# A change to a kernel

A Trainium2 kernel in Tile for eight cores. Each change is traced through the code before it is run; then its result is given, and at the end why.

## The inputs

From the reference program:

~~~python
kernel_name = 'mk_perceiver_d1_seqx_r2_09b28c'
~~~

The reference program's inputs, by name, type and shape, before any split over the cores:

~~~text
x: bfloat16 [8, 128, 512]
ctx_1024: bfloat16 [8, 2048, 512]
L0_xattn_Wq: bfloat16 [512, 512]
L0_xattn_Wk: bfloat16 [512, 512]
L0_xattn_Wv: bfloat16 [512, 512]
L0_xattn_Wo: bfloat16 [512, 512]
L0_xattn_bo: bfloat16 [512]
L0_attn_wq: bfloat16 [512, 1024]
L0_attn_wk_down: bfloat16 [512, 64]
L0_attn_wv_down: bfloat16 [512, 64]
L0_attn_wk_up: bfloat16 [32, 128]
L0_attn_wv_up: bfloat16 [32, 128]
L0_attn_wo: bfloat16 [1024, 512]
L0_ffn_Wg: bfloat16 [512, 8]
L0_ffn_Wu: bfloat16 [8, 512, 1024]
L0_ffn_Wd: bfloat16 [8, 1024, 512]
L0_ffn_W1: bfloat16 [512, 1024]
L0_ffn_W2: bfloat16 [1024, 512]
~~~

## The kernel

This version passes the check below.

~~~python
from concourse import mybir
import concourse.bass as bass
from concourse import masks
from concourse.libnrt import PhysicalAddress
from concourse.replica_groups import get_dma_mask_from_physical, logical_to_physical_core_id
AF = mybir.ActivationFunctionType
ALU = mybir.AluOpType
AX = mybir.AxisListType
BF = mybir.dt.bfloat16
F32 = mybir.dt.float32
RANK = ("core_a", "core_b", "hbm")
def input_shard_spec():
    return {"x": (RANK, None, None), "ctx_1024": (RANK, None, None)}
def kernel(tc, ins, outs):
    nc = tc.nc
    out = outs[0]
    from contextlib import ExitStack
    with ExitStack() as es:
        cst = es.enter_context(tc.tile_pool(name="cst", bufs=1))
        wts = es.enter_context(tc.tile_pool(name="wts", bufs=1))
        wk = es.enter_context(tc.tile_pool(name="wk", bufs=2))
        pp = es.enter_context(tc.psum_pool(name="pp", bufs=1))
        class Banks:
            def __init__(self, ids):
                self.ids, self.i = ids, 0
            def tile(self, shape, dt, name=None):
                b = self.ids[self.i % len(self.ids)]
                self.i += 1
                return pp.tile(shape, dt, name=f"bank{b}")
        pm, ps = Banks([0, 1]), Banks([2, 3, 4, 5])
        x_bf = cst.tile([128, 512], BF, name="x_bf")
        def wload(name, key, k, n, eng=nc.sync, src=None):
            t = wts.tile([128, k, n], BF, name=name)
            s = ins[key][:, :] if src is None else src
            eng.dma_start(out=t[:], in_=s.rearrange("(k p) n -> p k n", p=128))
            return t
        exp_ = es.enter_context(tc.tile_pool(name="exp_", bufs=10))
        big = tc.tile_pool(name="big", bufs=1)
        bigp = big.__enter__()
        ctx = ins["ctx_1024"]
        ctxT = [None] * 4
        def load_ctx(c, parts=1):
            ctxT[c] = bigp.tile([128, 4, 512], BF, name="ctxT", bufs=4)
            w = 512 // parts
            for i in range(parts):
                nc.sync.dma_start_transpose(out=ctxT[c][:, :, i * w:(i + 1) * w],
                                            in_=ctx[0, c * 512 + i * w:c * 512 + (i + 1) * w, :])
        def wbig(name, key, eng, parts=1):
            t = bigp.tile([128, 4, 512], BF, name=name)
            w = 512 // parts
            for i in range(parts):
                eng.dma_start(out=t[:, :, i * w:(i + 1) * w],
                              in_=ins[key][:, i * w:(i + 1) * w].rearrange("(k p) n -> p k n", p=128))
            return t
        wk_t = wbig("wk_t", "L0_xattn_Wk", nc.scalar, 2)
        load_ctx(0, 2)
        nc.sync.dma_start(out=x_bf[:], in_=ins["x"].rearrange("o n d -> (o n) d"))
        wv_t = wbig("wv_t", "L0_xattn_Wv", nc.sync)
        wq_t = wbig("wq_t", "L0_xattn_Wq", nc.sync)
        for c in range(1, 4):
            load_ctx(c)
        seq = [("L0_ffn_W1", None, 4), ("L0_ffn_W2", None, 8)]
        for e in range(8):
            seq += [("L0_ffn_Wu", e, 4), ("L0_ffn_Wd", e, 8)]
        ffw = []
        def load_ffn(pool, tag, cnt):
            for _ in range(cnt):
                key, e, k = seq[len(ffw)]
                t = pool.tile([128, k, 4096 // k], BF, name=tag)
                src = ins[key][:, :] if e is None else ins[key][e]
                nc.sync.dma_start(out=t[:], in_=src.rearrange("(k p) n -> p k n", p=128))
                ffw.append(t)
        wo_t = wload("wo_t", "L0_xattn_Wo", 4, 512)
        bo_t = cst.tile([128, 512], BF, name="bo_t")
        nc.gpsimd.memset(bo_t[:], 0.0)
        sel0 = cst.tile([128, 128], BF, name="sel0")
        nc.gpsimd.memset(sel0[:], 0.0)
        nc.gpsimd.memset(sel0[0:1, :], 1.0)
        nc.sync.dma_start(out=bo_t[0:1, :], in_=ins["L0_xattn_bo"].rearrange("(o d) -> o d", o=1))
        awq_t = wload("awq_t", "L0_attn_wq", 4, 1024)
        dn_t = wts.tile([128, 4, 128], BF, name="dn_t")
        nc.sync.dma_start(out=dn_t[:, :, 0:64], in_=ins["L0_attn_wk_down"].rearrange("(k p) n -> p k n", p=128))
        nc.sync.dma_start(out=dn_t[:, :, 64:128], in_=ins["L0_attn_wv_down"].rearrange("(k p) n -> p k n", p=128))
        kup = wts.tile([128, 2, 128], BF, name="kup")
        vup = wts.tile([128, 2, 128], BF, name="vup")
        nc.gpsimd.memset(kup[:], 0.0)
        nc.gpsimd.memset(vup[:], 0.0)
        for g in range(2):
            nc.sync.dma_start(out=kup[g * 32:(g + 1) * 32, g, :], in_=ins["L0_attn_wk_up"][:, :])
            nc.sync.dma_start(out=vup[64 + g * 32:64 + (g + 1) * 32, g, :], in_=ins["L0_attn_wv_up"][:, :])
        awo_t = wload("awo_t", "L0_attn_wo", 8, 512)
        wg_t = wload("wg_t", "L0_ffn_Wg", 4, 8)
        load_ffn(exp_, "fw", 10)
        ident = cst.tile([128, 128], BF, name="ident")
        masks.make_identity(nc, ident[:])
        cmask = cst.tile([128, 4, 128], BF, name="cmask")
        nc.gpsimd.memset(cmask[:], 0.0)
        nc.gpsimd.affine_select(out=cmask[:], in_=cmask[:], pattern=[[0, 4], [1, 128]],
                                compare_op=ALU.is_ge, fill=-1e30, base=0, channel_multiplier=-1)
        nc.scalar.preload_act_table_set("natural_log_exp_and_others")
        zw = cst.tile([128, 512], BF, name="zw")
        nc.vector.memset(zw[:], 0.0)
        eps = cst.tile([128, 1], F32, name="eps")
        nc.vector.memset(eps[:], 1e-5)
        ones = cst.tile([128, 128], BF, name="ones")
        nc.vector.memset(ones[:], 1.0)
        iota = cst.tile([128, 256], F32, name="iota")
        nc.gpsimd.iota(iota[:], pattern=[[1, 256]], base=0, channel_multiplier=0,
                       allow_small_or_imprecise_dtypes=True)
        tri = cst.tile([128, 128], BF, name="tri")
        nc.gpsimd.memset(tri[:], 1.0)
        nc.gpsimd.affine_select(out=tri[:], in_=tri[:], pattern=[[1, 128]],
                                compare_op=ALU.is_gt, fill=0.0, base=0, channel_multiplier=-1)
        wz = pm.tile([128, 512], F32, name="mm")
        def warm(dst, rhs, n=1):
            for _ in range(n):
                nc.tensor.matmul(dst, zw[:, 0:128], rhs, start=True, stop=True, skip_group_check=True)
        warm(wz[:], zw[:], 8)
        def stats(srcs):
            st = wk.tile([128, 2, 6], F32, name="ln_st")
            for i, sr_ in enumerate(srcs):
                nc.vector.bn_stats(st[:, i, :], sr_)
            mv = wk.tile([128, 2], F32, name="ln_mv")
            nc.vector.bn_aggr(mv[:], st[:, 0:len(srcs), :].rearrange("p a b -> p (a b)"))
            lv = wk.tile([128, 1], F32, name="ln_lv")
            nc.scalar.activation(lv[:], mv[:, 1:2], AF.Ln, bias=eps[:])
            rs = wk.tile([128, 1], F32, name="ln_rs")
            nc.scalar.activation(rs[:], lv[:], AF.Exp, scale=-0.5)
            return mv, rs
        def norm_t(srcs, name):
            mv, rs = stats(srcs)
            xc = cst.tile([128, 512], BF, name=name + "c")
            nmean = wk.tile([128, 1], F32, name="nmean")
            nc.vector.tensor_scalar_mul(nmean[:], mv[:, 0:1], -1.0)
            nc.vector.tensor_scalar(out=xc[:, 0:256], in0=srcs[0], scalar1=mv[:, 0:1], scalar2=None, op0=ALU.subtract)
            nc.scalar.activation(xc[:, 256:512], srcs[1], AF.Identity, bias=nmean[:])
            dg = wk.tile([128, 128], BF, name="dg")
            nc.vector.tensor_scalar(out=dg[:], in0=ident[:], scalar1=rs[:], scalar2=None, op0=ALU.mult)
            o = cst.tile([128, 4, 128], BF, name=name + "T")
            for i in range(2):
                t = pm.tile([128, 2, 128], F32, name="mm")
                for j in range(2):
                    k = i * 2 + j
                    nc.tensor.matmul(t[:, j, :], xc[:, k * 128:(k + 1) * 128], dg[:], start=True, stop=True)
                if i == 0:
                    nc.scalar.copy(o[:, 0:2, :], t[:])
                else:
                    nc.vector.tensor_copy(o[:, 2:4, :], t[:])
            return xc, rs, o
        qT = cst.tile([128, 4, 128], BF, name="qT")
        mv0, rs0 = stats([x_bf[:]])
        xln = cst.tile([128, 512], BF, name="xln")
        nc.vector.tensor_scalar(out=xln[:], in0=x_bf[:], scalar1=mv0[:, 0:1], scalar2=rs0[:],
                                op0=ALU.subtract, op1=ALU.mult)
        xlnT = cst.tile([128, 4, 128], BF, name="xlnT")
        def xtrans():
            t = pm.tile([128, 4, 128], BF, name="mm")
            for k in range(4):
                nc.tensor.transpose(t[:, k, :], xln[:, k * 128:(k + 1) * 128], ident[:])
            nc.scalar.copy(xlnT[:], t[:])
        def qproj():
            for i in range(2):
                qp = ps.tile([128, 2, 128], F32, name="sp")
                for jj in range(2):
                    j = i * 2 + jj
                    for k in range(4):
                        nc.tensor.matmul(qp[:, jj, :], wq_t[:, k, j * 128:(j + 1) * 128], xlnT[:, k, :],
                                         start=(k == 0), stop=(k == 3))
                if i == 0:
                    nc.vector.tensor_copy(qT[:, 0:2, :], qp[:])
                else:
                    nc.scalar.copy(qT[:, 2:4, :], qp[:])
        oacc = [pp.tile([128, 4, 65], F32, name=f"bank{6 + i}") for i in range(2)]
        KTs, vas, pts = {}, {}, {}
        def kproj(c, js, parts=1):
            if c not in KTs:
                KTs[c] = bigp.tile([128, 4, 512], BF, name="KT", bufs=2)
            w = 512 // parts
            kps = [(pm if c else ps).tile([128, 512], F32, name="mm") for j in js]
            for i in range(parts):
                for j, kp in zip(js, kps):
                    for k in range(4):
                        nc.tensor.matmul(kp[:, i * w:(i + 1) * w], wk_t[:, k, j * 128:(j + 1) * 128],
                                         ctxT[c][:, k, i * w:(i + 1) * w], start=(k == 0), stop=(k == 3))
            for j, kp in zip(js, kps):
                if c == 0 and j in (1, 2):
                    nc.scalar.copy(KTs[c][:, j, :], kp[:])
                else:
                    nc.vector.tensor_copy(KTs[c][:, j, :], kp[:])
        def vproj(m):
            c, u = divmod(m, 4)
            if u == 0:
                vas[c] = bigp.tile([128, 4, 8, 65], BF, name="va", bufs=2)
                nc.gpsimd.memset(vas[c][:, :, :, 64:65], 1.0)
            vp = pm.tile([128, 8, 64], F32, name="mm")
            for k in range(4):
                nc.tensor.matmul(vp[:], ctxT[c][:, k, u * 128:(u + 1) * 128], wv_t[:, k, :],
                                 start=(k == 0), stop=(k == 3))
            if m in (0, 4):
                nc.scalar.copy(vas[c][:, u, :, 0:64], vp[:])
            else:
                nc.vector.tensor_copy(vas[c][:, u, :, 0:64], vp[:])
        def scores(ms):
            for m in ms:
                pts[m] = wk.tile([128, 2, 4, 128], BF, name="pt", bufs=4)
            sps = {m: [ps.tile([128, 4, 128], F32, name="sp") for _ in range(2)] for m in ms}
            for m in ms:
                c, u = divmod(m, 4)
                for j in range(4):
                    for par in range(2):
                        r = slice(par * 64, par * 64 + 64)
                        nc.tensor.matmul(sps[m][par][:, j, :], KTs[c][r, j, u * 128:(u + 1) * 128], qT[r, j, :],
                                         start=True, stop=True)
            for m in ms:
                for par in range(2):
                    nc.scalar.activation(pts[m][:, par], sps[m][par][:], AF.Exp, scale=0.125)
        def pv(m):
            c, u = divmod(m, 4)
            for h in range(8):
                nc.tensor.matmul(oacc[h // 4][:, h % 4, :], pts[m][:, h % 2, h // 2, :], vas[c][:, u, h, :],
                                 start=(m == 0 and h % 4 == 0), stop=(m == 15), skip_group_check=True)
        ET = mybir.EngineType
        region = tc.manual_schedule(engines={ET.PE})
        region.__enter__()
        kproj(0, [0, 1], 2)
        kproj(0, [2])
        kproj(0, [3])
        xtrans()
        vproj(0)
        vproj(1)
        qproj()
        vproj(2)
        vproj(3)
        K, V = (lambda c, j: lambda: kproj(c, [j])), (lambda m: lambda: vproj(m))
        work = [[K(1, 0), K(1, 1)], [K(1, 2), K(1, 3), V(4)],
                [V(5), K(2, 0), K(2, 1)], [V(6), K(2, 2), K(2, 3), V(7)],
                [V(8), K(3, 0), K(3, 1), V(9)], [V(10), K(3, 2), K(3, 3), V(11)],
                [V(12), V(13), V(14)], [V(15)]]
        for p in range(8):
            scores([2 * p, 2 * p + 1])
            for i, item in enumerate(work[p]):
                item()
                left = len(work[p]) - 1 - i
                if 0 < p < 7 and left < 2:
                    pv(2 * p - 1 - left)
            if p == 7:
                pv(12)
                pv(13)
        res = []
        for i in range(2):
            res.append(pp.tile([128, 256], F32, name=f"bank{i}"))
            nc.tensor.matmul(res[i][:], ident[:], x_bf[:, i * 256:i * 256 + 256], start=True, stop=False,
                             skip_group_check=True)
            nc.tensor.matmul(res[i][:], sel0[:], bo_t[:, i * 256:i * 256 + 256], start=False, stop=False,
                             skip_group_check=True)
            if i == 0:
                pv(14)
                pv(15)
        pm, ps = Banks([2, 3]), Banks([4, 5, 6, 7])
        big.__exit__(None, None, None)
        late_cm = tc.tile_pool(name="late", bufs=5, reuse_waits="tile")
        late = late_cm.__enter__()
        load_ffn(late, "fl", 5)
        region.__exit__(None, None, None)
        region = tc.manual_schedule(engines={ET.PE, ET.DVE, ET.Activation})
        region.__enter__()
        rs = wk.tile([128, 8, 1], F32, name="rs")
        on = cst.tile([128, 8, 64], BF, name="on")
        for i in range(2):
            hs = slice(i * 4, i * 4 + 4)
            nc.vector.reciprocal(rs[:, hs, :], oacc[i][:, :, 64:65])
            nc.vector.tensor_tensor(out=on[:, hs, :], in0=oacc[i][:, :, 0:64],
                                    in1=rs[:, hs, :].broadcast_to([128, 4, 64]), op=ALU.mult)
        H = [slice(0, 256), slice(256, 512)]
        onf = on[:].rearrange("p h d -> p (h d)")
        wz = pm.tile([128, 512], F32, name="mm")
        warm(wz[:], zw[:], 2)
        oT = cst.tile([128, 4, 128], BF, name="oT")
        for i in range(2):
            t = ps.tile([128, 2, 128], BF, name="sp")
            for j in range(2):
                k = i * 2 + j
                nc.tensor.transpose(t[:, j, :], onf[:, k * 128:(k + 1) * 128], ident[:])
            if i == 0:
                nc.scalar.copy(oT[:, 0:2, :], t[:])
            else:
                nc.vector.tensor_copy(oT[:, 2:4, :], t[:])
        for kk in range(2):
            for i in range(2):
                for k in (2 * kk, 2 * kk + 1):
                    nc.tensor.matmul(res[i][:], oT[:, k, :], wo_t[:, k, H[i]], start=False, stop=(k == 3),
                                     skip_group_check=True)
        wz = pm.tile([128, 512], F32, name="mm")
        warm(wz[:], oT[:].rearrange("p a b -> p (a b)"), 5)
        spm = []
        for g in range(2):
            sp = ps.tile([128, 4, 128], F32, name="sp")
            nc.tensor.matmul(sp[:], ident[:], cmask[:], start=True, stop=False, skip_group_check=True)
            spm.append(sp)
        _, _, x1T = norm_t([r[:] for r in res], "x1")
        lat = pm.tile([128, 128], F32, name="mm")
        for k in range(4):
            nc.tensor.matmul(lat[:], dn_t[:, k, :], x1T[:, k, :], start=(k == 0), stop=(k == 3))
        latT = cst.tile([128, 128], BF, name="latT")
        nc.vector.tensor_copy(latT[:], lat[:])
        q2 = cst.tile([128, 8, 128], BF, name="q2")
        kvs = cst.tile([128, 4, 128], BF, name="kvs")
        def q2mm(dst, h):
            for k in range(4):
                nc.tensor.matmul(dst, awq_t[:, k, h * 128:(h + 1) * 128], x1T[:, k, :], start=(k == 0), stop=(k == 3))
        p2s = []
        def scores2(g):
            for i in range(g + 1):
                w = 4 // (g + 1)
                ws = slice(i * w, i * w + w)
                nc.tensor.matmul(spm[g][:, ws, :], kvs[:, g, :], q2[:, g * 4 + i * w:g * 4 + i * w + w, :],
                                 start=False, stop=True, skip_group_check=True)
            p2 = wk.tile([128, 4, 128], BF, name="p2")
            nc.scalar.activation(p2[:], spm[g][:], AF.Exp, scale=float(128 ** -0.5))
            p2s.append(p2)
        qq = [ps.tile([128, 4, 128], F32, name="sp") for _ in range(2)]
        for h in range(4):
            q2mm(qq[0][:, h, :], h)
        nc.scalar.copy(q2[:, 0:4, :], qq[0][:])
        kk = pm.tile([128, 2, 128], F32, name="mm")
        for g2 in range(2):
            nc.tensor.matmul(kk[:, g2, :], kup[:, g2, :], latT[:], start=True, stop=True)
        nc.vector.tensor_copy(kvs[:, 0:2, :], kk[:])
        vv = pm.tile([128, 2, 128], F32, name="mm")
        nc.tensor.matmul(vv[:], latT[:], vup[:], start=True, stop=True)
        nc.vector.tensor_copy(kvs[:, 2:4, :], vv[:])
        qb = pm.tile([128, 2, 128], F32, name="mm")
        for h in range(4, 6):
            q2mm(qq[1][:, h - 4, :], h)
        nc.scalar.copy(q2[:, 4:6, :], qq[1][:, 0:2, :])
        for h in range(6, 8):
            q2mm(qb[:, h - 6, :], h)
        nc.vector.tensor_copy(q2[:, 6:8, :], qb[:])
        scores2(0)
        wz = pm.tile([128, 512], F32, name="mm")
        warm(wz[:], q2[:, 0:4, :], 1)
        scores2(1)
        yn = cst.tile([128, 8, 128], BF, name="yn")
        yT = cst.tile([128, 8, 128], BF, name="yT")
        r2 = cst.tile([128, 8, 1], F32, name="r2")
        def pv2(g):
            p2 = p2s[g]
            hs = slice(g * 4, g * 4 + 4)
            sm = pm.tile([128, 4, 1], F32, name="mm")
            for hh in range(4):
                nc.tensor.matmul(sm[:, hh, :], p2[:, hh, :], ones[:, 0:1], start=True, stop=True)
            nc.vector.reciprocal(r2[:, hs, :], sm[:])
            yps2 = []
            for i in range(2):
                yp = ps.tile([128, 2, 128], F32, name="sp")
                h0 = g * 4 + i * 2
                for j in range(2):
                    nc.tensor.matmul(yp[:, j, :], p2[:, i * 2 + j, :], kvs[:, 2 + g, :], start=True, stop=True)
                yps2.append(yp)
                if i == 0:
                    nc.vector.tensor_tensor(out=yn[:, h0:h0 + 2, :], in0=yp[:],
                                            in1=r2[:, h0:h0 + 2, :].broadcast_to([128, 2, 128]), op=ALU.mult)
            return yps2[1]
        def yscale(g, yp):
            for j in range(2):
                h = g * 4 + 2 + j
                nc.scalar.activation(yn[:, h, :], yp[:, j, :], AF.Copy, scale=r2[:, h, :])
        def ytrans(p):
            t = pm.tile([128, 2, 128], BF, name="mm")
            for j in range(2):
                nc.tensor.transpose(t[:, j, :], yn[:, p * 2 + j, :], ident[:])
            (nc.vector.tensor_copy if p % 2 else nc.scalar.copy)(yT[:, p * 2:p * 2 + 2, :], t[:])
        def awo(k, i):
            nc.tensor.matmul(res[i][:], yT[:, k, :], awo_t[:, k, H[i]], start=False, stop=(k == 7),
                             skip_group_check=True)
        ps.i += 2
        yscale(0, pv2(0))
        wz = pm.tile([128, 512], F32, name="mm")
        warm(wz[:], p2s[0][:], 1)
        y1 = pv2(1)
        ytrans(0)
        yscale(1, y1)
        ytrans(1)
        for k in range(2):
            awo(k, 0), awo(k, 1)
        ytrans(2)
        ytrans(3)
        for k in range(2, 6):
            awo(k, 0), awo(k, 1)
        for i in range(2):
            for k in range(6, 8):
                awo(k, i)
        wz = pm.tile([128, 512], F32, name="mm")
        warm(wz[:], yT[:, 4:8, :], 6)
        x2c, rs2, x2T = norm_t([r[:] for r in res], "x2")
        gl = wk.tile([128, 1], F32, name="gl")
        nc.scalar.activation(gl[:], x2T[:, 0, 0:1], AF.Gelu)
        x2n = cst.tile([128, 512], BF, name="x2n")
        nc.gpsimd.tensor_scalar(out=x2n[:], in0=x2c[:], scalar1=rs2[:], scalar2=None, op0=ALU.mult)
        def router(xT):
            lg = pm.tile([128, 8], F32, name="mm")
            for k in range(4):
                nc.tensor.matmul(lg[:], xT[:, k, :], wg_t[:, k, :], start=(k == 0), stop=(k == 3))
            return lg
        def top2(lg):
            mx = wk.tile([128, 8], F32, name="mx")
            nc.vector.max(out=mx[:], in_=lg[:])
            mi = wk.tile([128, 8], mybir.dt.uint32, name="mi")
            nc.vector.max_index(out=mi[:], in_max=mx[:], in_values=lg[:])
            mif = wk.tile([128, 2], F32, name="mif")
            nc.vector.tensor_copy(mif[:], mi[:, 0:2])
            return mx, mif
        def gate(mx):
            df = wk.tile([128, 1], F32, name="df")
            nc.vector.tensor_tensor(out=df[:], in0=mx[:, 0:1], in1=mx[:, 1:2], op=ALU.subtract)
            nc.scalar.activation(df[:], df[:], AF.Tanh, scale=0.5)
            cw = wk.tile([128, 2], F32, name="cw")
            nc.vector.tensor_scalar(out=cw[:, 0:1], in0=df[:], scalar1=0.5, scalar2=0.5, op0=ALU.mult, op1=ALU.add)
            nc.vector.tensor_scalar(out=cw[:, 1:2], in0=df[:], scalar1=-0.5, scalar2=0.5, op0=ALU.mult, op1=ALU.add)
            return cw
        lg = router(x2T)
        hTs, srs, xes = {}, {}, {}
        def up(e, f, rhs, hps):
            i, ff = divmod(f, 4)
            if ff == 0:
                hps.append(ps.tile([128, 4, 128], F32, name="sp"))
            u_t = ffw[2 * e + 2]
            o_ = hps[i][:, ff, :]
            for k in range(4):
                r_ = rhs[:, k, 0:128]
                if e >= 0:
                    nc.tensor.matmul(o_.shape_from_register(srs[e]), u_t[:, k, f * 128:(f + 1) * 128],
                                     r_.shape_from_register(srs[e]), start=(k == 0), stop=(k == 3))
                else:
                    nc.tensor.matmul(o_, u_t[:, k, f * 128:(f + 1) * 128], r_, start=(k == 0), stop=(k == 3))
            if ff == 3:
                if i == 0:
                    hTs[e] = wk.tile([128, 8, 128], BF, name="hT")
                ho = hTs[e][:, i * 4:(i + 1) * 4, :]
                if e >= 0:
                    sa = nc.scalar.shape_register(0)
                    nc.scalar.activation(ho.shape_from_register(sa), hps[i][:].shape_from_register(sa), AF.Gelu)
                else:
                    nc.scalar.activation(ho, hps[i][:], AF.Gelu)
        hps = []
        for f in range(5):
            up(-1, f, x2T, hps)
        mx, mif = top2(lg)
        mk1 = wk.tile([128, 8], BF, name="mk1")
        nc.vector.tensor_scalar(out=mk1[:], in0=iota[:, 0:8], scalar1=mif[:, 0:1], scalar2=None, op0=ALU.is_equal)
        mk = wk.tile([128, 8], BF, name="mk")
        nc.vector.scalar_tensor_tensor(out=mk[:], in0=iota[:, 0:8], scalar=mif[:, 1:2], in1=mk1[:],
                                       op0=ALU.is_equal, op1=ALU.add)
        dt_ = pm.tile([128, 8], F32, name="mm")
        nc.tensor.matmul(dt_[:], tri[:], mk[:], start=True, stop=False, skip_group_check=True)
        for e in range(7):
            nc.tensor.matmul(dt_[:, e + 1:8], ones[:], mk[:, e:e + 1].broadcast_to([128, 7 - e]),
                             start=False, stop=(e == 6), skip_group_check=True)
        ct = pm.tile([128, 16], F32, name="mm")
        nc.tensor.matmul(ct[0:1, 0:8], ones[:, 0:1], mk[:], start=True, stop=False, skip_group_check=True)
        for e in range(7):
            nc.tensor.matmul(ct[0:1, 9 + e:16], ones[:, 0:1], mk[:, e:e + 1].broadcast_to([128, 7 - e]),
                             start=False, stop=(e == 6), skip_group_check=True)
        for f in range(5, 8):
            up(-1, f, x2T, hps)
        dst = wk.tile([128, 2], F32, name="dst")
        junk = wk.tile([128, 8], F32, name="junk")
        for i in range(2):
            nc.vector.scalar_tensor_tensor(out=junk[:], in0=iota[:, 0:8], scalar=mif[:, i:i + 1], in1=dt_[:],
                                           op0=ALU.is_equal, op1=ALU.mult, accum_out=dst[:, i:i + 1])
        cti = wk.tile([1, 16], mybir.dt.int32, name="cti")
        nc.vector.tensor_scalar(out=cti[0:1, 0:8], in0=ct[0:1, 0:8], scalar1=40.0, scalar2=128.0, op0=ALU.max,
                                op1=ALU.min)
        nc.vector.tensor_scalar(out=cti[0:1, 9:16], in0=ct[0:1, 9:16], scalar1=256.0, scalar2=None, op0=ALU.min)
        P1 = wk.tile([128, 256], BF, name="P1", bufs=1)
        nc.vector.tensor_scalar(out=P1[:], in0=iota[:], scalar1=dst[:, 0:1], scalar2=None, op0=ALU.is_equal)
        P = wk.tile([128, 256], BF, name="P", bufs=1)
        nc.vector.scalar_tensor_tensor(out=P[:], in0=iota[:], scalar=dst[:, 1:2], in1=P1[:],
                                       op0=ALU.is_equal, op1=ALU.add)
        cw = gate(mx)
        o_v = []
        def shared_down(f):
            for i in range(2):
                nc.tensor.matmul(res[i][:], hTs[-1][:, f, :], ffw[1][:, f, H[i]], start=False, stop=False,
                                 skip_group_check=True)
        def multi_load(eng, lo, hi, mn, mxv):
            return nc.values_load_multi_w_load_instructions(cti[0:1, lo:hi], [eng], min_val=mn, max_val=mxv,
                                                            skip_runtime_bounds_check_because="clamped above")[1]
        for f in range(2):
            shared_down(f)
        n_r = multi_load(ET.PE, 0, 8, 40, 128)
        xcT = cst.tile([128, 4, 384], BF, name="xcT")
        nc.gpsimd.memset(xcT[:, :, 256:384], 0.0)
        xps = []
        for i in range(2):
            xp = pm.tile([128, 2, 256], F32, name="mm")
            for kk in range(2):
                k = i * 2 + kk
                nc.tensor.matmul(xp[:, kk, :], x2n[:, k * 128:(k + 1) * 128], P[:], start=True, stop=True)
            xps.append(xp)
        for c in range(2):
            cs = slice(c * 128, c * 128 + 128)
            nc.scalar.copy(xcT[:, 0:2, cs], xps[0][:, :, cs])
            nc.vector.tensor_copy(xcT[:, 2:4, cs], xps[1][:, :, cs])
        for f in range(2, 4):
            shared_down(f)
        ycT = cst.tile([128, 4, 384], BF, name="ycT")
        yps = []
        for i in range(2):
            yp = pm.tile([128, 2, 128], F32, name="mm")
            nc.tensor.matmul(yp[:], zw[:, 0:128], zw[:, 0:256], start=True, stop=True)
            yps.append(yp)
        def expert_up(e):
            if len(ffw) < 18:
                load_ffn(exp_, "fw", min(2, 18 - len(ffw)))
            srs[e] = nc.tensor.shape_register(e)
            nc.tensor.move_shape([srs[e]], [[(1, n_r[e])]])
            nc.scalar.move_shape([nc.scalar.shape_register(0)], [[(128, 4), (1, n_a[e])]])
            if e == 0:
                xe = xcT
                o_v.append(0)
            else:
                if e == 1:
                    o_v[1:] = multi_load(ET.DVE, 9, 16, 0, 256)
                xe = wk.tile([128, 4, 128], BF, name="xe", bufs=3)
                nc.vector.tensor_copy(xe[:], xcT[:, :, bass.ds(o_v[e], 128)])
            hps = []
            for f in range(8):
                up(e, f, xe, hps)
        def expert_down(e, half):
            d_t = ffw[2 * e + 3]
            for jj in range(2):
                j = half * 2 + jj
                for f in range(8):
                    nc.tensor.matmul(yps[half][:, jj, :].shape_from_register(srs[e]), d_t[:, f, j * 128:(j + 1) * 128],
                                     hTs[e][:, f, :].shape_from_register(srs[e]), start=(f == 0), stop=(f == 7))
            sl = slice(0, 128) if e == 0 else bass.ds(o_v[e], 128)
            nc.vector.tensor_copy(ycT[:, half * 2:half * 2 + 2, sl], yps[half][:])
        region.__exit__(None, None, None)
        region = tc.manual_schedule(engines={ET.PE})
        region.__enter__()
        n_a = multi_load(ET.Activation, 0, 8, 40, 128)
        expert_up(0)
        Pab = []
        for i in range(2):
            Pab.append(wk.tile([128, 256], BF, name=f"Pw{i}", bufs=1))
            nc.gpsimd.tensor_scalar(out=Pab[i][:], in0=iota[:], scalar1=dst[:, i:i + 1], scalar2=cw[:, i:i + 1],
                                    op0=ALU.is_equal, op1=ALU.mult)
        Pw = wk.tile([128, 256], BF, name="Pw", bufs=1)
        nc.gpsimd.tensor_tensor(out=Pw[:], in0=Pab[0][:], in1=Pab[1][:], op=ALU.add)
        PwT = cst.tile([128, 2, 128], BF, name="PwT")
        for e in range(1, 8):
            expert_up(e)
            if e < 5:
                shared_down(e + 3)
            expert_down(e - 1, 0)
            expert_down(e - 1, 1)
            if e == 1:
                rr = wk.tile([128, 16], F32, name="rr")
                nc.vector.tensor_copy(rr[:, 0:8], rs[:].rearrange("p a b -> p (a b)"))
                nc.vector.tensor_copy(rr[:, 8:16], r2[:].rearrange("p a b -> p (a b)"))
                okl = wk.tile([128, 16], F32, name="okl")
                nc.vector.tensor_scalar(out=okl[:], in0=rr[:], scalar1=1e-15, scalar2=None, op0=ALU.is_ge)
                okc = wk.tile([128, 1], F32, name="okc")
                nc.vector.scalar_tensor_tensor(out=rr[:], in0=rr[:], scalar=1e15, in1=okl[:], op0=ALU.is_le, op1=ALU.mult,
                                               accum_out=okc[:])
                okb = wk.tile([128, 1], BF, name="okb")
                nc.vector.tensor_copy(okb[:], okc[:])
            if e == 4:
                fl = ps.tile([128, 1], F32, name="sp")
                nc.tensor.matmul(fl[0:1, :], ones[:, 0:1], okb[:], start=True, stop=True)
                fli = wk.tile([1, 1], mybir.dt.int32, name="fli")
                nc.vector.tensor_scalar(out=fli[:], in0=fl[0:1, :], scalar1=2047.5, scalar2=None, op0=ALU.is_lt)
            if e == 3:
                t = ps.tile([128, 2, 128], BF, name="sp")
                for i in range(2):
                    nc.tensor.transpose(t[:, i, :], Pw[:, i * 128:(i + 1) * 128], ident[:])
                nc.scalar.copy(PwT[:], t[:])
        every = [exp_.tile([128, 8, 256], BF, name="fw") for i in range(2)]
        fins = []
        expert_down(7, 0)
        expert_down(7, 1)
        ts = {}
        for h in range(2):
            for b in range(2):
                ts[h, b] = ps.tile([128, 2, 128], BF, name="sp")
                for jj in range(2):
                    nc.tensor.transpose(ts[h, b][:, jj, :], ycT[:, h * 2 + jj, b * 128:(b + 1) * 128], ident[:])
        for h in range(2):
            ycs = [wk.tile([128, 256], BF, name=f"yc{h}{b}", bufs=1) for b in range(2)]
            (nc.scalar.copy if h == 0 else nc.vector.tensor_copy)(ycs[0][:], ts[h, 0][:].rearrange("p j d -> p (j d)"))
            nc.vector.tensor_copy(ycs[1][:], ts[h, 1][:].rearrange("p j d -> p (j d)"))
            for b in range(2):
                nc.tensor.matmul(res[h][:], PwT[:, b, :], ycs[b][:], start=False, stop=(b == 1), skip_group_check=True)
            fin = wk.tile([128, 256], BF, name="fin")
            nc.scalar.copy(fin[:], res[h][:])
            fins.append(fin)
        unsafe = nc.values_load(fli[0:1, 0:1], min_val=0, max_val=1, skip_runtime_bounds_check_because="0 or 1 by construction")
        late_cm.__exit__(None, None, None)
        with tc.If(unsafe > 0, preferred_fallthrough_block=False), tc.tile_pool(name="sl", bufs=1) as sl:
            pm = ps = Banks([2, 3, 4, 5, 6, 7])
            ctxS = sl.tile([128, 4, 2048], BF, name="A")
            for m in range(16):
                cx = sl.tile([128, 512], BF, name="cx", bufs=2)
                nc.sync.dma_start(out=cx[:], in_=ctx[0, m * 128:(m + 1) * 128, :])
                t = pm.tile([128, 4, 128], BF)
                for k in range(4):
                    nc.tensor.transpose(t[:, k, :], cx[:, k * 128:(k + 1) * 128], ident[:])
                nc.vector.tensor_copy(ctxS[:, :, m * 128:(m + 1) * 128], t[:])
            wkv = sl.tile([128, 8, 512], BF, name="B")
            for i, key in enumerate(("L0_xattn_Wk", "L0_xattn_Wv")):
                nc.sync.dma_start(out=wkv[:, i * 4:i * 4 + 4, :], in_=ins[key].rearrange("(k p) n -> p k n", p=128))
            on = cst.tile([128, 8, 64], BF, name="on")
            def shifted_exp(blocks, scale, n, pdst):
                nb = len(blocks)
                mxs = sl.tile([128, 4], F32, name="mxs", bufs=2)
                for i, b in enumerate(blocks):
                    nc.vector.reduce_max(out=mxs[:, i:i + 1], in_=b, axis=AX.X)
                neg = sl.tile([128, 1], F32, name="neg", bufs=2)
                nc.vector.reduce_max(out=neg[:], in_=mxs[:, 0:nb], axis=AX.X)
                nc.vector.tensor_scalar_mul(neg[:], neg[:], -scale)
                sms = sl.tile([128, 4], F32, name="sms", bufs=2)
                for i, b in enumerate(blocks):
                    nc.scalar.activation(pdst[:, i * n:(i + 1) * n], b, AF.Exp, bias=neg[:], scale=scale,
                                         accum_out=sms[:, i:i + 1])
                inv = sl.tile([128, 1], F32, name="inv", bufs=2)
                nc.vector.reduce_sum(out=inv[:], in_=sms[:, 0:nb], axis=AX.X)
                nc.vector.reciprocal(inv[:], inv[:])
                return inv
            for j in range(4):
                KTs_ = sl.tile([128, 2048], BF, name="KTs")
                Vs = sl.tile([128, 16, 128], BF, name="Vs")
                for c in range(4):
                    kp = pm.tile([128, 512], F32)
                    for k in range(4):
                        nc.tensor.matmul(kp[:], wkv[:, k, j * 128:(j + 1) * 128], ctxS[:, k, c * 512:(c + 1) * 512],
                                         start=(k == 0), stop=(k == 3))
                    nc.vector.tensor_copy(KTs_[:, c * 512:(c + 1) * 512], kp[:])
                    vp = pm.tile([128, 4, 128], F32)
                    for u in range(4):
                        m = c * 4 + u
                        for k in range(4):
                            nc.tensor.matmul(vp[:, u, :], ctxS[:, k, m * 128:(m + 1) * 128],
                                             wkv[:, 4 + k, j * 128:(j + 1) * 128], start=(k == 0), stop=(k == 3))
                    nc.scalar.copy(Vs[:, c * 4:c * 4 + 4, :], vp[:])
                for par in range(2):
                    r = slice(par * 64, par * 64 + 64)
                    blocks = []
                    for c in range(4):
                        b = pm.tile([128, 512], F32)
                        nc.tensor.matmul(b[:], qT[r, j, :], KTs_[r, c * 512:(c + 1) * 512], start=True, stop=True)
                        blocks.append(b[:])
                    P_ = sl.tile([128, 2048], BF, name="P_")
                    inv = shifted_exp(blocks, 0.125, 512, P_)
                    o_ps = pp.tile([128, 64], F32, name="bank0")
                    for c in range(4):
                        t = pm.tile([128, 4, 128], BF)
                        for u in range(4):
                            m = c * 4 + u
                            nc.tensor.transpose(t[:, u, :], P_[:, m * 128:(m + 1) * 128], ident[:])
                        PT = sl.tile([128, 4, 128], BF, name="PT", bufs=2)
                        nc.vector.tensor_copy(PT[:], t[:])
                        for u in range(4):
                            m = c * 4 + u
                            nc.tensor.matmul(o_ps[:], PT[:, u, :], Vs[:, m, r], start=(m == 0), stop=(m == 15))
                    nc.scalar.activation(on[:, 2 * j + par, :], o_ps[:], AF.Copy, scale=inv[:])
            def tblocks(src, n, name):
                o = cst.tile([128, n, 128], BF, name=name)
                for i in range(0, n, 4):
                    t = pm.tile([128, 4, 128], BF)
                    for k in range(4):
                        nc.tensor.transpose(t[:, k, :], src[:, (i + k) * 128:(i + k + 1) * 128], ident[:])
                    nc.vector.tensor_copy(o[:, i:i + 4, :], t[:])
                return o
            oT = tblocks(on[:].rearrange("p h d -> p (h d)"), 4, "oT")
            res = [pp.tile([128, 256], F32, name=f"bank{i}") for i in range(2)]
            for i in range(2):
                nc.tensor.matmul(res[i][:], ident[:], x_bf[:, H[i]], start=True, stop=False, skip_group_check=True)
                nc.tensor.matmul(res[i][:], sel0[:], bo_t[:, H[i]], start=False, stop=False, skip_group_check=True)
                for k in range(4):
                    nc.tensor.matmul(res[i][:], oT[:, k, :], wo_t[:, k, H[i]], start=False, stop=(k == 3),
                                     skip_group_check=True)
            _, _, x1T = norm_t([r[:] for r in res], "x1")
            lat = pm.tile([128, 128], F32)
            for k in range(4):
                nc.tensor.matmul(lat[:], dn_t[:, k, :], x1T[:, k, :], start=(k == 0), stop=(k == 3))
            latT = cst.tile([128, 128], BF, name="latT")
            nc.vector.tensor_copy(latT[:], lat[:])
            kvp = pm.tile([128, 4, 128], F32)
            for g in range(2):
                nc.tensor.matmul(kvp[:, g, :], kup[:, g, :], latT[:], start=True, stop=True)
            nc.tensor.matmul(kvp[:, 2:4, :], latT[:], vup[:], start=True, stop=True)
            kvs = cst.tile([128, 4, 128], BF, name="kvs")
            nc.vector.tensor_copy(kvs[:], kvp[:])
            cmn = sl.tile([128, 128], BF, name="cmn")
            nc.gpsimd.memset(cmn[:], 0.0)
            nc.gpsimd.affine_select(out=cmn[:], in_=cmn[:], pattern=[[-1, 128]], compare_op=ALU.is_ge, fill=-1e30,
                                    base=0, channel_multiplier=1)
            yn = cst.tile([128, 8, 128], BF, name="yn")
            for h in range(8):
                qp = pm.tile([128, 128], F32)
                for k in range(4):
                    nc.tensor.matmul(qp[:], awq_t[:, k, h * 128:(h + 1) * 128], x1T[:, k, :], start=(k == 0),
                                     stop=(k == 3))
                qh = sl.tile([128, 128], BF, name="qh", bufs=2)
                nc.vector.tensor_copy(qh[:], qp[:])
                b = pm.tile([128, 128], F32)
                nc.tensor.matmul(b[:], ident[:], cmn[:], start=True, stop=False)
                nc.tensor.matmul(b[:], qh[:], kvs[:, h // 4, :], start=False, stop=True)
                ph = sl.tile([128, 128], BF, name="ph", bufs=2)
                inv = shifted_exp([b[:]], float(128 ** -0.5), 128, ph)
                t = pm.tile([128, 128], BF)
                nc.tensor.transpose(t[:], ph[:], ident[:])
                phT = sl.tile([128, 128], BF, name="phT", bufs=2)
                nc.vector.tensor_copy(phT[:], t[:])
                yp = pm.tile([128, 128], F32)
                nc.tensor.matmul(yp[:], phT[:], kvs[:, 2 + h // 4, :], start=True, stop=True)
                nc.scalar.activation(yn[:, h, :], yp[:], AF.Copy, scale=inv[:])
            yT = tblocks(yn[:].rearrange("p h d -> p (h d)"), 8, "yT")
            for i in range(2):
                for k in range(8):
                    nc.tensor.matmul(res[i][:], yT[:, k, :], awo_t[:, k, H[i]], start=False, stop=(k == 7),
                                     skip_group_check=True)
            _, _, x2T = norm_t([r[:] for r in res], "x2")
            mx, mif = top2(router(x2T))
            cw = gate(mx)
            cwe = sl.tile([128, 8], F32, name="cwe")
            cwt = sl.tile([128, 8], F32, name="cwt")
            nc.vector.tensor_scalar(out=cwt[:], in0=iota[:, 0:8], scalar1=mif[:, 0:1], scalar2=cw[:, 0:1],
                                    op0=ALU.is_equal, op1=ALU.mult)
            nc.vector.tensor_scalar(out=cwe[:], in0=iota[:, 0:8], scalar1=mif[:, 1:2], scalar2=cw[:, 1:2],
                                    op0=ALU.is_equal, op1=ALU.mult)
            nc.vector.tensor_tensor(out=cwe[:], in0=cwe[:], in1=cwt[:], op=ALU.add)
            acc = sl.tile([128, 512], F32, name="acc")
            for i in range(2):
                nc.vector.tensor_copy(acc[:, H[i]], res[i][:])
            for e in range(-1, 8):
                ws = []
                for i, tag in enumerate("AB"):
                    key, ee, k = seq[2 * e + 2 + i]
                    w_ = sl.tile([128, k, 4096 // k], BF, name=tag)
                    nc.sync.dma_start(out=w_[:], in_=(ins[key][:, :] if ee is None else ins[key][ee]).rearrange(
                        "(k p) n -> p k n", p=128))
                    ws.append(w_)
                hT_ = sl.tile([128, 8, 128], BF, name="hTs")
                for i in range(2):
                    hp = pm.tile([128, 4, 128], F32)
                    for ff in range(4):
                        f = i * 4 + ff
                        for k in range(4):
                            nc.tensor.matmul(hp[:, ff, :], ws[0][:, k, f * 128:(f + 1) * 128], x2T[:, k, :],
                                             start=(k == 0), stop=(k == 3))
                    nc.scalar.activation(hT_[:, i * 4:i * 4 + 4, :], hp[:], AF.Gelu)
                yp = pm.tile([128, 512], F32)
                for f in range(8):
                    nc.tensor.matmul(yp[:], hT_[:, f, :], ws[1][:, f, :], start=(f == 0), stop=(f == 7))
                nc.vector.scalar_tensor_tensor(out=acc[:], in0=yp[:], scalar=1.0 if e < 0 else cwe[:, e:e + 1],
                                               in1=acc[:], op0=ALU.mult, op1=ALU.add)
            for h in range(2):
                nc.gpsimd.tensor_copy(fins[h][:], acc[:, H[h]])
        GROUPS = [range(4, 8), range(1, 4)]
        with tc.collective(replica_groups=[list(range(8))], shared_outs=[every[0][:], every[1][:]], sems=4) as cc:
            for arm in tc.SwitchCoreId([ET.Pool]):
                first, rank = arm.logical - arm.logical % 8, arm.logical % 8
                phys = [logical_to_physical_core_id(first + r, arm.node_id_4 & 1, trn_type="TRN2") for r in range(8)]
                emask = [get_dma_mask_from_physical(p, phys[0]) for p in phys]
                if rank == 0:
                    cc.wait_entry_barrier(synchronizes=[every[0][:], every[1][:]])
                    for h in range(2):
                        for g in range(2):
                            cc.wait_inc(cc.sems[2 * h + g], sum(bin(emask[r]).count("1") for r in GROUPS[g]),
                                        acquire=[every[h][:, GROUPS[g][0]:GROUPS[g][-1] + 1, :]])
                    continue
                to = PhysicalAddress.from_phys(phys[0])
                for h in range(2):
                    cc.remote_dma(every[h][:, rank, :], fins[h][:], remote_sem=cc.sems[2 * h + (rank not in GROUPS[0])],
                                  pid=to.pnc, routing_id=to.rid, dma_engine_mask=emask[rank])
        region.__exit__(None, None, None)
        ov = out.rearrange("r p f -> p r f")
        with tc.If(nc.sync.partition_id() == 0):
            for h in range(2):
                nc.sync.dma_start(out=ov[:, 0, H[h]], in_=fins[h][:])
            for h in range(2):
                for g in GROUPS:
                    sl = slice(g[0], g[-1] + 1)
                    nc.sync.dma_start(out=ov[:, sl, H[h]], in_=every[h][:, sl, :])
~~~

## The check

Each version is built for the chip and then run in the instruction-level simulator with its race detector on. The run must end, and the outputs must be finite and agree with the reference within bounds. A version can fail by a data race, a semaphore race, a deadlock, NaN or inf, wrong values, a read of memory that it has not written, or a refusal by the build. The simulator fills memory that was never written with NaN and refuses most reads of bytes that still belong to an earlier tile. Tile gives a tile its slot at its first write; tiles of one tag take their slots in the order in which the code first writes them, while other ready work may be reordered; a deadlock over slots is found when the kernel is built. The race detector takes semaphore waits and drains, with what follows from them, as order. Queue order serves between TensorE's matmuls and transposes, except in the row-tile case below; on another engine it does not order a compute instruction's write after an earlier compute instruction's read, whatever the distance. It also counts as data races, when nothing orders them, two engines on one PSUM bank and 32-partition quadrant, reads included; two matmuls from different row tiles of one tiling mode into one bank and quadrant; and two Pool instructions in which different Q7 cores both read or both write the same 16 partitions, the cores being counted from each operand's start partition. A wait on an engine's compute instruction covers its earlier compute instructions. Most reads of SBUF or PSUM bytes last written under another tensor's name are refused, padding included.

## Change 1, to the kernel above

~~~diff
--- before.py
+++ after.py
@@ -578,6 +578,9 @@
                 nc.scalar.copy(PwT[:], t[:])
         every = [exp_.tile([128, 8, 256], BF, name="fw") for i in range(2)]
         fins = []
+        yps[:] = [ps.tile([128, 2, 128], F32, name="sp") for _ in range(2)]
+        for yp in yps:
+            nc.vector.memset(yp[:], 0.0)
         expert_down(7, 0)
         expert_down(7, 1)
         ts = {}
~~~

### Trace

1. The diff has one hunk, placed after the loop over `e in range(1, 8)` and before `expert_down(7, 0)`.
   - `yps[:] = [ps.tile([128, 2, 128], F32, name="sp") ...]` replaces both entries of `yps` in place. It draws two tiles from `ps` (`Banks([4, 5, 6, 7])`) and moves the `ps` counter by two.
   - `nc.vector.memset(yp[:], 0.0)` writes each new tile on VectorE.
   - Not edited but touched: the banks of `ts`, and the source of the two last copies into `ycT`.

2. Names. `expert_down` reads `yps[half]` from the enclosing scope. Slice assignment keeps the list object, so its matmuls and copy for expert 7 see the new tiles. `yp` is rebound in `kernel`; `pv2` has a local `yp` and `yscale` a parameter, so nothing reads the old binding. This closes at once.

3. Which banks? After `pm, ps = Banks([2, 3]), Banks([4, 5, 6, 7])` the counter starts at 0.
   - oT takes 4,5; `spm` 6,7; `qq` 4,5; then `ps.i += 2` gives 8.
   - `pv2(0)` takes 4,5 and `pv2(1)` 6,7 (12). Shared `up` takes 4,5; e=0 6,7; e=1 4,5; e=2 6,7; e=3 4,5 (22).
   - The `e == 3` transpose takes 6; e=4 takes 7,4; `fl` takes 5 (26).
   - e=5 takes 6,7; e=6 4,5; e=7 6,7 (32).
   - The new `yps` take 4 and 5 (34). The four `ts` then take 6,7,4,5, where they had 4,5,6,7.

4. Can the memsets meet live data in banks 4 and 5? The previous tiles there are the `hps` of e=6, last read by `nc.scalar.activation(ho..., hps[i][:]..., AF.Gelu)`. The memset is the new tile's first write, so the slot comes only after that Gelu. Tile's semaphore orders the memset behind it, and the Gelu itself follows the matmuls. No two engines are in that bank together.

5. Is there a cycle over slots? The memset needs Gelu of e=6, which needs `up(6)`, which needs the DVE copy into `xe` for e=6. None of these needs the new tiles. The region now fixes only PE, so the memset may move among the DVE work, but only to where its slot is free. On PE, `expert_down(7, 0)` needs the memset and Gelu of e=7; both come from earlier work.
   For the later tags, ts[0,0] in bank 6 and ts[0,1] in bank 7 need Gelu of e=7. ts[1,0] in bank 4 needs the half-0 `tensor_copy`, and ts[1,1] in bank 5 the half-1 copy. The transposes read `ycT`, which those copies write, and the copies precede them without needing any `ts`. No cycle.

6. Is the operand legal? A float32 memset into PSUM by VectorE is a four-byte write, which the Trainium skill's PSUM page allows. Each tile is 1 KiB per partition, within a 2 KiB bank.

7. Do VectorE zeros upset accumulation? The PSUM page says VectorE writes leave has_written bits alone and a first_mm matmul clears the bits over the bank and overwrites. In `expert_down` each `jj` opens with `start=(f == 0)`, then f=1..7 add on bits just set. The `jj=1` start clears the bits of columns 0..127 as well, but `jj=0` ended at f=7 and its data stays. Values are the eight-term sums in the first n columns. The memset is a tracked write of the tile, so the first matmul waits for it.

8. What lies in columns n..127? Previously these held zeros or an earlier expert's values; now zeros from the memset, so the full read `yps[half][:]` sees only written bytes. Are they ever used? n is the count clamped to at least 40, and the offset `o_v[7]` is the sum of the first seven counts. With two picks for each of 128 rows the counts total 256, so expert 7's real columns end at 256. Everything past its count lies at column 256 or more of `ycT`, whose width is 384. The transposes read `b * 128:(b + 1) * 128` for b = 0, 1, hence 0..255 only. If the count is 0, the offset is 256 and the write 256..383 still fits.
   Columns 0..255 remain covered: expert e writes 128 columns, the next starts at most 128 further, and the DVE copies overlap in tracked order.

9. What of the old tiles in banks 2 and 3? Their last readers are now the copies of `expert_down(6, ...)`. Nothing takes those banks until the `tc.If` block's `Banks([2, 3, 4, 5, 6, 7])`, whose tiles wait for release. Moving expert 7 off them drops no wait that anything else used. `res` stays in banks 0 and 1, so the final accumulation is untouched.

10. Weighing. No fault was found. The riskiest access is the memset into banks 4 and 5, which held expert 6's activations; the Gelu read releases the slot before the first write. Next is the bank reuse by ts[1,0] and ts[1,1], closed by the `tensor_copy` into `ycT` that they depend on. The forecast is a pass.

Verdict before the run: it passes the check (chance of passing: 94 in 100).

### Result

The version passed the check.

## Why change 1 passed

A near version read memory that it had not written, or went out of bounds:

~~~text
concourse.bass_interp.WorkerFailure: Worker process crashed during simulation: 1 (exit code 1), 2 (exit code 1), 3 (exit code 1), 4 (exit code 1), 5 (exit code 1), 6 (exit code 1), 7 (exit code 1), 8 (exit code 1)
Worker 1 raised RuntimeError: Attempt to read data for psum tensor bank4_1878 (id: 129) accessed memory that's potentially conflicting with
- bank4_1051 (line 29, id: 103)
- bank4_1282 (line 29, id: 113)
~~~

From that version to this one:

~~~diff
--- before.py
+++ after.py
@@ -580,4 +580,6 @@
         fins = []
         yps[:] = [ps.tile([128, 2, 128], F32, name="sp") for _ in range(2)]
+        for yp in yps:
+            nc.vector.memset(yp[:], 0.0)
         expert_down(7, 0)
         expert_down(7, 1)
~~~

`expert_down(7, half)` draws columns of the new tile through `shape_from_register(srs[e])`, so each of the eight-step accumulations writes only the first n columns of 128, with n clamped to 40..128. The copy `nc.vector.tensor_copy(ycT[:, half * 2:half * 2 + 2, sl], yps[half][:])` reads all of them. The break would come there: in a fresh tile the columns past n belong to whatever lay in bank 4 or 5 before.

`nc.vector.memset(yp[:], 0.0)` writes all 2 × 128 columns under the new name first. In the kernel before the change the same job was done by `nc.tensor.matmul(yp[:], zw[:, 0:128], zw[:, 0:256], start=True, stop=True)` on the old tiles.

The near version drops only the memset loop. Its message names a read of `bank4_1878` whose bytes still conflict with `bank4_1051` and `bank4_1282`; likely this is the copy of half 0 reading `yps[0]`, which falls on bank 4. The deciding rule, from the check, is that most reads of bytes last written under another tensor's name are refused.

Values hold too: a VectorE write leaves the has_written bits alone (the Trainium skill's PSUM page), and `start=(f == 0)` overwrites. The columns past expert 7's count land at 256 or more in `ycT`, and the transposes read 0..255.

On a chip. No chip run of this version is shown, and a pass in the simulator leaves that open.

The trace in hindsight. The real cause was reached in step 8, which decided the case: the full read `yps[half][:]` against a partial write, closed by the memset. Steps 5 to 7 support it with slot order, a legal four-byte PSUM write and `start=(f == 0)`. 

Recounted, the `ps` counter stands at 32 after expert 7's `up`, so the new tiles take banks 4 and 5 and `ts` takes 6, 7, 4, 5, as step 3 says. Step 10 puts the slot release first as the riskiest access; the near run shows the partial write of step 8 to be the one that fails without the memset. The pass settles, for the simulator, the doubts over slots and bank order.

To carry over. When a fresh PSUM tile replaces one that is written through a register-held shape but read whole, check that something writes every column of the new tile under its own name before the first full read.
